# A change to a kernel

A Trainium2 kernel in Tile. Each change is traced through the code before it is run; then its result is given, and at the end why.

## The inputs

From the reference program:

~~~python
kernel_name = 'mk_conv_preact_d4_conv_nhwc128_35ac63'
~~~

The reference program's inputs, by name, type and shape:

~~~text
x: float32 [4, 56, 56, 128]
L0_conv_wq: float32 [128, 128]
L0_conv_bq: float32 [128]
L0_conv_wk: float32 [128, 128]
L0_conv_bk: float32 [128]
L0_conv_wv: float32 [128, 128]
L0_conv_bv: float32 [128]
L0_conv_wo: float32 [128, 128]
L0_conv_bo: float32 [128]
L0_conv_w1: float32 [128, 512]
L0_conv_b1: float32 [512]
L0_conv_w2: float32 [512, 128]
L0_conv_b2: float32 [128]
L0_conv_g1: float32 [128]
L0_conv_be1: float32 [128]
L0_conv_g2: float32 [128]
L0_conv_be2: float32 [128]
L1_conv_We: float32 [128, 256]
L1_conv_be: float32 [128]
L1_conv_Wn: float32 [128, 256]
L1_conv_bn: float32 [128]
L2_conv_wK: float32 [2, 1, 32, 16, 16, 2]
L2_conv_wKs: float32 [32, 1]
L2_conv_bKs: float32 [32]
L2_conv_wQ: float32 [2, 1, 32, 16, 16, 2]
L2_conv_wQs: float32 [32, 1]
L2_conv_bQs: float32 [32]
L2_conv_wV: float32 [2, 1, 32, 16, 16, 2]
L2_conv_wVs: float32 [32, 1]
L2_conv_bVs: float32 [32]
L2_conv_wP: float32 [2, 32, 1, 32, 32, 2]
L2_conv_wPs: float32 [1, 32]
L2_conv_bPs: float32 [1]
L2_conv_wM0: float32 [2, 1, 1, 32, 32, 2]
L2_conv_wM0s: float32 [1, 1]
L2_conv_bM0s: float32 [1]
L2_conv_wM1: float32 [2, 1, 1, 32, 32, 2]
L2_conv_wM1s: float32 [1, 1]
L2_conv_bM1s: float32 [1]
L2_conv_norm_g: float32 [6]
L2_conv_norm_b: float32 [6]
L3_conv_W: float32 [128, 128, 3, 1]
L3_conv_b: float32 [128]
~~~

## The kernel

This version passes the check below. Parts that the changes do not touch are left out, as marked.

~~~python
import math
from contextlib import ExitStack
import numpy as np
import concourse.bacc as bacc
import concourse.bass as bass
import concourse.tile as tile
from concourse import mybir
from concourse.bass_utils import run_bass_kernel_spmd
F32 = mybir.dt.float32
AF = mybir.ActivationFunctionType
ALU = mybir.AluOpType
AX = mybir.AxisListType
PSUM = bass.MemoryType.PSUM
DRAM = bass.MemoryType.DRAM
P = 128
B = 4
HH = 56
TOK = HH * HH
NB = 448
NBLK = TOK // NB
WIN = 49
NPAIR = TOK // (2 * WIN)
KC = 112
NKC = TOK // KC
HEADS = 32
def bc(ap, axis, n):
    ap = ap.unsqueeze(axis)
    shape = list(ap.shape)
    shape[axis] = n
    return ap.to_broadcast(shape)
def blk(j):
    return slice(j * NB, (j + 1) * NB)
class Env:
    pass
def host_constants():
    f = np.float32
    c = {}
    c["ident"] = np.eye(P, dtype=f)
    c["g4"] = np.kron(np.eye(P // 4), np.full((4, 4), 0.25)).astype(f)
    m = np.full((98, 98), -1e30, f)
    m[:49, :49] = 0
    m[49:, 49:] = 0
# ... lines 43 to 55 stand in the diff
    nc.vector.tensor_scalar_mul(k.nident, k.ident, -1.0)
    k.ones = pool.tile([P, P], F32, name="c_ones")
    nc.vector.memset(k.ones, 1.0)
    k.ones_c = pool.tile([P, P], F32, name="c_ones_c")
    nc.vector.memset(k.ones_c, 1.0 / P)
    k.centre = pool.tile([P, P], F32, name="c_centre")
    nc.vector.tensor_scalar_add(k.centre, k.ident, -1.0 / P)
    k.ones_px = pool.tile([P, P], F32, name="c_ones_px")
    nc.vector.memset(k.ones_px, 1.0 / (HH * P))
    k.eps = pool.tile([P, 1], F32, name="c_eps")
    nc.vector.memset(k.eps, 1e-5)
def l0_host(i):
    f = np.float32
    w = {n: i["L0_conv_" + n] for n in ("wq", "wk", "wv", "wo", "w1")}
    for n in ("bq", "bk", "bv", "bo", "b2", "g1", "be1", "g2", "be2"):
        w[n] = i["L0_conv_" + n].reshape(P, 1)
    w["b1"] = i["L0_conv_b1"].reshape(4, P).T
    w["w2"] = i["L0_conv_w2"].reshape(4, P, P).transpose(1, 0, 2)
    for n in "qk":
        wt = np.zeros((P, 2, P), f)
        bt = np.zeros((P, 2), f)
        for p in range(2):
            for j in range(2):
                h = 2 * p + j
                wt[:, p, 64 * j:64 * j + 32] = i["L0_conv_w" + n][:, 32 * h:32 * h + 32]
                bt[64 * j:64 * j + 32, p] = i["L0_conv_b" + n][32 * h:32 * h + 32]
        if n == "k":
            bt[32] = 1.0
            bt[96] = 1.0
        w["w" + n + "2"] = wt
        w["b" + n + "2"] = bt
    return {"w0_" + n: v for n, v in w.items()}
def load_weights(k, pool, I, prefix, w=None, only=None, but=(), queue=None):
    w = w or Env()
    for n, ap in I.items():
        if n.startswith(prefix) and (only is None or n[len(prefix):] in only) and n[len(prefix):] not in but:
            t = pool.tile(list(ap.shape), F32, name="t_" + n)
            (queue or k.nc.sync).dma_start(t, ap)
            setattr(w, n[len(prefix):], t)
    return w
def window_order(x):
    x = np.roll(x, (-3, -3), (1, 2)).reshape(B, 8, 7, 8, 7, P)
    return x.transpose(0, 5, 1, 3, 2, 4).reshape(B, P, TOK)
def group_norm_stats(k, pool, psum, xt, tag):
    nc = k.nc
    st = pool.tile([P, NBLK, 6], F32, tag=tag + "st", name="gn_st")
    for j in range(NBLK):
        nc.vector.bn_stats(st[:, j, :], xt[:, blk(j)])
    mv = pool.tile([P, 2], F32, tag=tag + "mv", name="gn_mv")
    nc.vector.bn_aggr(mv, st.rearrange("p a b -> p (a b)"))
    ps = psum.tile([P, 512], F32, tag="mm", name="gn_ps")
    nc.tensor.matmul(ps[:, 0:1], k.g4, mv[:, 0:1], start=True, stop=True)
    mr = pool.tile([P, 2], F32, tag=tag + "mr", name="gn_mr")
    nc.vector.tensor_copy(mr[:, 0:1], ps[:, 0:1])
    t = pool.tile([P, 1], F32, tag=tag + "t", name="gn_t")
    nc.vector.tensor_sub(t, mv[:, 0:1], mr[:, 0:1])
    nc.vector.tensor_mul(t, t, t)
    nc.vector.tensor_add(t, t, mv[:, 1:2])
    ps2 = psum.tile([P, 512], F32, tag="mm", name="gn_ps2")
    nc.tensor.matmul(ps2[:, 0:1], k.g4, t, start=True, stop=True)
    nc.scalar.activation(t, ps2[:, 0:1], AF.Sqrt, bias=k.eps)
    nc.vector.reciprocal(mr[:, 1:2], t)
    return mr
def apply_norm(k, out, xt, mr):
    k.nc.vector.tensor_scalar(out, xt, mr[:, 0:1], mr[:, 1:2], ALU.subtract, ALU.mult)
def layer_norm(k, pool, psum, src, dst, g, be):
    nc = k.nc
    for j0 in range(0, NBLK, 4):
        js = list(range(j0, min(j0 + 4, NBLK)))
        n = 32 * len(js)
        pv = psum.tile([P, 512], F32, tag="acc", name="ln_pv")
        for q, j in enumerate(js):
            pm = psum.tile([P, 512], F32, tag="mm", name="ln_pm")
            nc.tensor.matmul(pm[:, :NB], k.ones_c, src[:, blk(j)], start=True, stop=True)
            nc.vector.tensor_sub(dst[:, blk(j)], src[:, blk(j)], pm[:, :NB])
            sq = pool.tile([P, NB], F32, tag="sq", name="ln_sq", bufs=2)
            nc.scalar.activation(sq, dst[:, blk(j)], AF.Square)
            nc.tensor.matmul(pv[32 * q:32 * q + 32, :NB], k.ones_c[:, 0:32], sq, start=True, stop=True)
        r = pool.tile([P, NB], F32, tag="rs", name="ln_r", bufs=2)
        nc.scalar.activation(r[:n], pv[:n, :NB], AF.Sqrt, bias=k.eps[:n])
# ... lines 136 to 151 left out
def window_attention(k, w, xw, xf):
    nc, tc = k.nc, k.tc
    scale = 1.0 / math.sqrt(32.0)
    with ExitStack() as es:
        big = es.enter_context(tc.tile_pool(name="w_big", bufs=1))
# ... lines 157 to 178 left out
        for p0 in range(0, NPAIR, 4):
# ... lines 180 to 187 left out
            mask = bc(bc(k.wmask, 1, 4), 1, 4)
# ... lines 189 to 199 left out
            for i in range(4):
                pt = psum.tile([P, 4, P], F32, tag="acc", name="w_pt")
                for h in range(4):
                    nc.tensor.transpose(pt[:T2, h, :T2], sm[:, h, i, :], k.ident[:T2, :T2])
# ... lines 204 to 213 left out
def fast_windows(k, w, xw, xf, mr):
    nc, tc = k.nc, k.tc
    scale = 1.0 / math.sqrt(32.0)
    heads = [slice(32 * h, 32 * h + 32) for h in range(4)]
    halves = [slice(0, 64), slice(64, P)]
    N = 8 * WIN
    NG = TOK // N
    BUFS = 3
    with ExitStack() as es:
        big = es.enter_context(tc.tile_pool(name="w_big", bufs=1))
# ... lines 224 to 228 left out
        for i in range(BUFS):
# ... lines 230 to 241 left out
            fixed.append((xg, kT, qd, vd, pT))
# ... lines 243 to 262 left out
        def score(g):
# ... lines 264 to 271 left out
            nc.scalar.activation(pT[:, :16 * WIN].rearrange("p (a n) -> p a n", a=2), ss[:, :, :8 * WIN], AF.Exp,
                                 scale=scale, bias=k.wkeys)
# ... lines 274 to 288 left out
        def turn(g):
            o = outs.pop(g)
            pt = bank()
            for a in range(2):
                for par in range(2):
                    nc.tensor.transpose(pt[:, (2 * a + par) * P:(2 * a + par + 1) * P],
                                        o[:, a, par].rearrange("p h d -> p (h d)"), k.ident)
# ... lines 296 to 310 left out
def global_attention(k, w, xf):
    nc, tc = k.nc, k.tc
    scale = 1.0 / math.sqrt(32.0)
    with ExitStack() as es:
        big = es.enter_context(tc.tile_pool(name="a_big", bufs=1))
# ... lines 316 to 323 left out
        for j in range(NBLK):
            for p in range(2):
                pm = psum.tile([P, 512], F32, tag="mm", name="a_pk")
                nc.tensor.matmul(pm[:, :NB], w.wk2[:, p, :], h1[:, blk(j)], start=True, stop=True)
                evac(k, 1, ka[:, p, blk(j)], pm[:, :NB], w.bk2[:, p:p + 1])
                pm = psum.tile([P, 512], F32, tag="mm", name="a_pq")
                nc.tensor.matmul(pm[:, :NB], w.wq2[:, p, :], h1[:, blk(j)], start=True, stop=True)
                for i in range(2):
                    o = slice(64 * i, 64 * i + 64)
                    evac(k, i, qa[o, p, i, blk(j)], pm[o, :NB], w.bq2[o, p:p + 1])
# ... lines 334 to 387 left out
def fast_attention(k, w, xf):
    nc, tc = k.nc, k.tc
    scale = 1.0 / math.sqrt(32.0)
    heads = [slice(32 * h, 32 * h + 32) for h in range(4)]
    half = (slice(0, 64), slice(64, 128))
    with ExitStack() as es:
        big = es.enter_context(tc.tile_pool(name="f_big", bufs=1))
# ... lines 395 to 399 left out
        with tc.tile_pool(name="f_ln", bufs=2) as lk, tc.tile_pool(name="f_ps0", bufs=2, space=PSUM) as psum, \
# ... lines 401 to 403 left out
            for j in range(NBLK + 2):
# ... lines 405 to 410 left out
                if j < 2:
                    continue
# ... lines 413 to 456 left out
        def flush(all_=False):
# ... lines 458 to 460 left out
            while late and (all_ or late[0][0] < n):
                _, f, *a = late.pop(0)
                if f is finish:
                    a.append(bank(n % 2))
                    n += 1
                f(*a)
        with tc.manual_schedule(engines={mybir.EngineType.PE}):
            for j in range(NBLK):
# ... lines 469 to 472 left out
                while t < 96:
# ... lines 474 to 482 left out
                    while 4 * (done + 1) <= t:
                        sums(j, done, acc)
                        late.append((n + 2, values, j, done, po, None))
# ... lines 486 to 494 left out
                late.append((n + 2, values, j, 24, po, p24))
                late.append((n + 2, nc.scalar.copy, raw, po[:, :NB]))
                late.append((n + 3, finish, j, raw, acc, p24))
# ... lines 498 to 504 left out
def centre(k, pool, centred, src, squares, j):
    nc = k.nc
    nc.tensor.matmul(centred, k.centre, src, start=True, stop=True)
    squares[j] = pool.tile([P, centred.shape[1]], F32, tag="sq", name="n_sq")
    nc.scalar.activation(squares[j], centred, AF.Square)
def inverse_deviation(k, pool, psum, squares, bufs=2):
    nc = k.nc
    n = squares.shape[1]
# ... lines 513 to 518 left out
def attention_bias(k, w, pool):
    nc = k.nc
    with k.tc.tile_pool(name="b_ps", bufs=1, space=PSUM) as psum:
# ... lines 522 to 525 left out
        for f in range(4):
            nc.tensor.matmul(ps[:, 4 + f:5 + f], w.w1[:, f * P:(f + 1) * P], w.be2, start=True, stop=True)
        for n, t, g in (("fq", w.wq, w.g1), ("fk", w.wk, w.g1), ("fv", w.wv, w.g1), ("f1", w.w1, w.g2)):
            f = pool.tile(list(t.shape), F32, name="w_" + n)
            nc.vector.tensor_scalar_mul(f, t, g)
            setattr(w, n, f)
        for i, (n, bias) in enumerate((("bvo", w.bo), ("fbq", w.bq), ("fbk", w.bk), ("fbv", w.bv))):
            f = pool.tile([P, 1], F32, name="w_" + n)
            nc.vector.tensor_add(f, ps[:, i:i + 1], bias)
            setattr(w, n, f)
# ... lines 536 to 540 left out
def norm_steps(k, x, b, wk, psum):
# ... lines 542 to 549 left out
    nc.tensor.matmul(ps[:, 0:1], k.g4, mv[:, 0:1], start=True, stop=True)
# ... lines 551 to 556 left out
    nc.tensor.matmul(ps[:, 1:2], k.g4, t[:, 0:1], start=True, stop=True)
# ... lines 558 to 565 left out
def input_norms(k, x, pool, wk, psum, between):
# ... lines 567 to 601 left out
    nc.tensor.matmul(pt[0:1, :P], top, k.ident, start=True, stop=True)
    nc.vector.tensor_reduce(k.longest, pt[0:1, :P], AX.X, ALU.max)
def score_bounds(k, w, bounds, wk, psum, limits=(76.0, 64.0)):
    nc = k.nc
    ps = psum.tile([1, 2, 2, 2, P], F32, tag="z_p", name="z_p", bufs=1)
    for layer in range(2):
        for i, (wt, bias) in enumerate(((w.wq, w.bq), (w.wk, w.bk))):
# ... lines 609 to 617 left out
            nc.tensor.matmul(ps[:, layer, i, 1, :], bias, k.ident, start=not layer, stop=True)
    yield
    for layer in range(2):
# ... lines 621 to 623 left out
        bounds.append((both, limits[layer]))
# ... lines 625 to 631 left out
def scores_are_small(k, bounds, pool, wk):
# ... lines 633 to 644 left out
    nc.vector.tensor_scalar(k.small, top, math.sqrt(32.0), None, ALU.is_lt)
    return nc.values_load(k.small[0:1, 0:1], min_val=0, max_val=1)
def mlp(k, w, xf, xw, x1, st):
    nc, tc = k.nc, k.tc
    N = 8 * WIN
    with ExitStack() as es:
        big = es.enter_context(tc.tile_pool(name="m_big", bufs=1))
# ... lines 652 to 654 left out
        parts = [slice(wi * N, (wi + 1) * N) for wi in range(8)]
# ... lines 656 to 664 left out
        for wi in range(9):
            if wi < 8:
                pc = psum.tile([P, 512], F32, tag="mm", name="m_pc", bufs=4)
                centre(k, wk, pc[:, :N], xf[:, parts[wi]], squares, wi)
                nc.scalar.copy(y[:, parts[wi]], pc[:, :N])
            if wi:
                yb = y[:, parts[wi - 1]]
                nc.vector.tensor_mul(yb, yb, inverse_deviation(k, wk, psum, squares.pop(wi - 1), 8))
        ahead = hidden(parts[0])
        for wi, ts in enumerate(parts):
            hT = ahead
            if wi < 7:
                ahead = hidden(parts[wi + 1])
            po = psum.tile([P, 512], F32, tag="acc", name="m_po")
            for f in range(4):
                nc.tensor.matmul(po[:, :N], w.w2[:, f, :], hT[:, f, :], start=(f == 0), stop=(f == 3))
# ... lines 681 to 692 left out
def edge_layer(k, w, x1, st):
# ... lines 694 to 697 left out
    with ExitStack() as es:
        big = es.enter_context(tc.tile_pool(name="e_big", bufs=1))
# ... lines 700 to 726 left out
        def output(j, rest, sums):
            po = psum.tile([P, 512], F32, tag="mm", name="e_po")
            nc.tensor.matmul(po[:, :NB], w.Wn[:, 0, :], xg[:, blk(j)], start=True, stop=False)
            nc.tensor.matmul(po[:, :NB].rearrange("p (l n) -> p l n", l=8), w.nWn, bc(rest, 2, HH),
# ... lines 731 to 736 left out
        with tc.manual_schedule(engines={mybir.EngineType.PE, mybir.EngineType.Activation, mybir.EngineType.DVE}):
# ... lines 738 to 741 left out
            for j in range(NBLK):
                pa, a, c = ready.pop(j)
                acc = psum.tile([P, 4, 512], F32, name="e_acc", bufs=1)
                rest = wk.tile([P, 8], F32, name="e_rest")
                at = {"d": 0, "p": nd}
                for g, e in enumerate(EDGE_TURNS):
# ... lines 748 to 757 left out
                    for q in range(4):
                        for r, o in enumerate(quarters):
                            nc.tensor.matmul(acc[quarters[q], r, :NB], k.ident[o, o],
# ... lines 761 to 768 left out
                    if g == 9:
                        nc.vector.tensor_reduce(rest, c[:, :, 0:nd], AX.X, ALU.add)
                sums = wk.tile([P, 4, NB], F32, name="e_sums")
                nc.scalar.copy(sums, acc[:, :, :NB])
                last = j, rest, sums
                project(j + 2)
            finish(last[0], output(*last))
def edge_weights(k, w, pool):
    for n, t in (("nbe", w.be), ("nbn", w.bn), ("nWn", w.Wn[:, 1, :])):
        r = pool.tile(list(t.shape), F32, name="e_" + n)
        k.nc.vector.tensor_scalar_mul(r, t, -1.0)
        setattr(w, n, r)
def l1_host(i):
    We, Wn = i["L1_conv_We"], i["L1_conv_Wn"]
    W2 = Wn[:, P:].T.reshape(4, 1, 32, P)
    return {
        "w1_W1": We[:, :P].T, "w1_W2": We[:, P:].T, "w1_be": i["L1_conv_be"].reshape(P, 1),
        "w1_Wn": Wn.T.reshape(2, P, P).transpose(1, 0, 2), "w1_bn": i["L1_conv_bn"].reshape(P, 1),
        "w1_Wnq": np.broadcast_to(W2, (4, 4, 32, P)).reshape(4, P, P).transpose(1, 0, 2),
# ... lines 788 to 795 left out
def l2_constants():
    f = np.float32
# ... lines 798 to 801 left out
    def fh(freqs, scale):
        t = 2 * np.pi * np.outer(h, freqs) / 56
        x = [np.concatenate([np.cos(t), -np.sin(t)], 1), np.concatenate([np.sin(t), np.cos(t)], 1)]
        n = len(freqs)
        ix = [np.concatenate([-m[:, n:], m[:, :n]], 1) for m in x]
        return np.stack([np.stack(x, 1), np.stack(ix, 1)], 1) * scale
    def pad(m):
        return np.concatenate([m, np.zeros(m.shape[:-1] + (64 - m.shape[-1],))], -1)
    s = math.sqrt(ND) / NPIX
# ... lines 811 to 814 left out
    sym[:28, :28] = (np.eye(28) + neg) / 2
    sym[28:56, 28:56] = (np.eye(28) - neg) / 2
    def stacked(m):
        o = np.zeros((2, 64) + m.shape[2:])
        o[:, :56] = np.moveaxis(m, 1, 0)
        return o.reshape((P,) + m.shape[2:])
    c["fs"] = np.stack([stacked(pad(fh(RS, v)).transpose(0, 2, 1, 3).reshape(56, 2, P))
                        for v in (s, s * math.sqrt(2))], 1)
    fr = [stacked(pad(fh(RR, v))[:, 0]) for v in (s * math.sqrt(2), s)]
# ... lines 824 to 826 left out
    c["fv"] = np.concatenate([v, np.zeros((8,) + v.shape[1:]), v, np.zeros((8,) + v.shape[1:])])
    t = 2 * np.pi * np.outer(np.arange(56), h) / 56
    c["gh"] = np.stack([np.concatenate([np.cos(t), -np.sin(t)]), np.concatenate([np.sin(t), np.cos(t)])], 1)
    a = 2 * np.pi * np.outer(np.arange(32), w) / 128
    ck = np.where(np.arange(32) == 0, 1.0, 2.0)[:, None]
    c["gw"] = np.concatenate([ck * np.cos(a), -ck * np.sin(a)] * 2)
    c["gv"] = np.concatenate([ck ** 0.5 * np.cos(a), -ck ** 0.5 * np.sin(a)] * 2)
# ... lines 834 to 839 left out
    c["qm"] = m.reshape(P, 4)
# ... lines 841 to 846 left out
    c["qm4"] = m.reshape(P, 5)
    return {n: np.ascontiguousarray(v, f) for n, v in c.items()}
def l2_host(i):
    f = np.float32
    g = {n[len("L2_conv_"):]: v for n, v in i.items() if n.startswith("L2_conv_")}
    w = {}
    def every(v):
        return np.broadcast_to(v, (P,) + v.shape)
# ... lines 855 to 857 left out
    for x, n in enumerate("QK"):
        v = g["w" + n][:, 0]
        v = np.concatenate([v[0][:, :12], v[1]], 1).transpose(1, 3, 2, 0)
# ... lines 861 to 867 left out
        j = list(RS).index(42)
# ... lines 869 to 873 left out
    at = [list(RS).index(r) for r in (12, 13, 40, 41)]
# ... lines 875 to 879 left out
    w["qk4"] = apart.reshape(P, 2, 2, 2, HEADS)
    def rows_of(v):
        v = v.transpose((0, 2, 3, 1) + tuple(range(4, v.ndim)))
        v = v.reshape((2, 60) + v.shape[3:])
        return np.concatenate([v, np.zeros((2, 4) + v.shape[2:], f)], 1).reshape((P,) + v.shape[2:])
    w["qk"] = rows_of(main)
    w["qkr"] = rows_of(back)
    w["qks"] = every(np.stack([g["wQs"][:, 0], g["wKs"][:, 0]]))
    ws = np.stack([g["wQs"][:, 0], g["wKs"][:, 0]]).reshape(2, 2, 2, 8).transpose(2, 0, 1, 3).reshape(2, 1, 2, 16)
    w["qksh"] = np.broadcast_to(ws, (2, 64, 2, 16)).reshape(P, 2, 16)
    def by_head(v):
        v = v[ORDER].reshape(2, 16, 56, 4, 8, 2).transpose(3, 0, 1, 5, 4, 2)
        return v.reshape(P, 2, 8, 56)
    def rows(v):
        return np.concatenate([v[0][:, :24], v[1]], 1)
    v = np.zeros((HEADS, 56, 32, 2), f)
    v[:, :16, :16], v[:, 40:, :16] = g["wV"][0, 0], g["wV"][1, 0]
    w["V"] = by_head(v)
    w["Vrev"] = by_head(v[:, -np.arange(56) % 56])[:32, :, 0]
# ... lines 899 to 904 left out
    w["eye"] = np.eye(HH, dtype=f)
# ... lines 906 to 909 left out
    for n in ("M0", "M1"):
        m = rows(g["w" + n][:, :, 0])[0].transpose(0, 2, 1).copy()
        m[0, :, 0] = 0
        w[n] = np.concatenate([m, m])
        w[n + "rev"] = w[n][np.r_[-np.arange(56) % 56, -np.arange(56) % 56], :, 0]
    w["ms"] = every(np.concatenate([g[n].ravel() for n in ("wM0s", "bM0s", "wM1s", "bM1s")]))
    return {"w2_" + n: v for n, v in w.items()}
def normed_images(k, w, st, b, pools, x2d, xad, ready):
# ... lines 918 to 938 left out
    nc.tensor.matmul(ps[:, 0:1], k.g4, mv[:, 0:1], start=True, stop=True)
# ... lines 940 to 953 left out
    nc.tensor.matmul(ps[:, 1:2], k.g4, t1, start=True, stop=True)
# ... lines 955 to 1045 left out
def value_weights(k, I, w, dd):
    nc, tc = k.nc, k.tc
    with ExitStack() as es:
        wk = es.enter_context(tc.tile_pool(name="d_wk", bufs=1))
        load_weights(k, wk, I, "w2_", w, ("V", "Vrev", "P"))
        half = wk.tile([32, 2, HH], F32, name="d_half")
        nc.vector.tensor_add(half[:, 0, :], w.V[0:32, 0, 0, :], w.Vrev[:, 0, :])
        nc.vector.tensor_sub(half[:, 1, :], w.V[0:32, 1, 0, :], w.Vrev[:, 1, :])
        nc.vector.tensor_scalar_mul(w.V[0:32, :, 0, :], half, 0.5)
        m = wk.tile([P, 8, HH], F32, name="d_m")
        nc.vector.tensor_scalar_add(m, w.V[:, 0], w.pvh[:, 1:2])
# ... lines 1057 to 1059 left out
        nc.vector.tensor_mul(t, w.P[:, 1], w.V[:, 1])
# ... lines 1061 to 1063 left out
        nc.vector.tensor_mul(t2, w.P[:, 0], w.V[:, 1])
        nc.vector.tensor_add(d[:, 1], d[:, 1], t2)
        f = wk.tile([P, 3, 8, HH], F32, name="d_f")
        for ri in range(2):
            flat = d[:, ri].rearrange("p c r -> p (c r)")
            nc.vector.scalar_tensor_tensor(flat, w.V[:, ri].rearrange("p c r -> p (c r)"), w.pvh[:, 0:1], flat,
# ... lines 1070 to 1074 left out
def score_weights(nc, pool, qk, qkr, qks, m, out):
    for x in range(2):
        col0 = qk[:, x, :, 0, :]
        nc.vector.tensor_add(col0[:, 0], col0[:, 0], qkr[:, x, 0])
        nc.vector.tensor_sub(col0[:, 1], col0[:, 1], qkr[:, x, 1])
# ... lines 1080 to 1082 left out
        if qk.shape[3] > 1:
            s = pool.tile([P, HEADS], F32, tag="s", name="q_skip")
            nc.vector.tensor_scalar_mul(s, qks[:, x], m[:, 1:2])
            rest = qk[:, x, 0, 1:, :]
            nc.vector.tensor_add(rest, rest, bc(s, 1, rest.shape[1]))
    t = pool.tile([P] + list(out.shape[2:]), F32, tag="t", name="q_t")
    for n, (i, op) in enumerate(((1, ALU.add), (0, ALU.subtract))):
        nc.vector.tensor_mul(out[:, n], qk[:, 0, 0], qk[:, 1, n])
        nc.vector.tensor_mul(t, qk[:, 0, 1], qk[:, 1, i])
        nc.vector.tensor_tensor(out[:, n], out[:, n], t, op)
def attention_weights(k, I, w, st):
    nc, tc = k.nc, k.tc
    with ExitStack() as es:
        big = es.enter_context(tc.tile_pool(name="q_big", bufs=1))
        wk = es.enter_context(tc.tile_pool(name="q_wk", bufs=2))
        load_weights(k, big, I, "w2_", w, ("qk", "qkr", "qk4"))
        g = big.tile([P, 2, 16, HEADS], F32, name="q_g")
        score_weights(nc, wk, w.qk, w.qkr, w.qks, k.qm, g)
        g4 = big.tile([P, 2, 1, HEADS], F32, name="q_g4")
        score_weights(nc, wk, w.qk4[:, :, 0].rearrange("p x r (c h) -> p x r c h", c=1), w.qk4[:, :, 1], w.qks, k.qm4, g4)
        nc.vector.tensor_scalar_mul(g4[:, 1], g4[:, 1], k.qm4[:, 4:5])
# ... lines 1104 to 1115 left out
        with tc.tile_pool(name="q_ps0", bufs=2, space=PSUM) as psum:
# ... lines 1117 to 1127 left out
        with tc.tile_pool(name="q_ps", bufs=1, space=PSUM) as psum:
            for bp in range(2):
# ... lines 1130 to 1134 left out
                def add(u, x, rows, b2, start=False, stop=False):
                    for hb in range(4):
                        for i in range(2):
                            if b2 is None or b2 == i:
                                o = halves[i] if rows is None else rows
# ... lines 1140 to 1152 left out
                for b2 in range(2):
                    b = 2 * bp + b2
                    for n in range(2):
                        u = wk.tile([P, HEADS, HH], F32, tag="u0", name="q_u4", bufs=3)
                        nc.vector.tensor_mul(u, bc(Tp[:, n, b, :HH], 1, HEADS), bc(g4[:, n, 0, :], 2, HH))
# ... lines 1158 to 1165 left out
                nc.scalar.activation(scf, scf, AF.Exp, scale=1.0 / math.sqrt(ND))
# ... lines 1167 to 1170 left out
        with tc.tile_pool(name="q_ps1", bufs=2, space=PSUM) as psum:
            at = st.AT.rearrange("p (i f) b t -> p b i f t", f=2)
            for b in range(B):
                for i0 in range(0, 8, 4):
                    pt = psum.tile([P, 4, P], F32, name="q_pt")
                    for i in range(4):
                        ii = 2 * (i0 + i)
                        nc.tensor.transpose(pt[:112, i, :], sc[:, b, ii:ii + 2, :].rearrange("p h s -> p (h s)"), k.ident)
                    for i in range(4):
                        copy(k, i, at[:, b, i0 + i], pt[:112, i, :].rearrange("p (f t) -> p f t", f=2)[:, :, :at.shape[4]])
            eye = big.tile([112, 16, HH], F32, name="q_eye")
            fold = big.tile([112, HH], F32, name="q_fold")
            nc.sync.dma_start(fold[:HH], I["w2_eye"])
            nc.sync.dma_start(fold[HH:], I["w2_eye"])
            nc.gpsimd.tensor_mul(eye, bc(fold, 1, 16), bc(pv, 2, HH))
            pa = psum.tile([P, 2, 64], F32, name="q_pa")
            nc.vector.memset(st.AbT, 0.0)
            for b2 in range(2):
                o = slice(64 * b2, 64 * b2 + HH)
                for hp in range(16):
                    nc.tensor.matmul(pa[o], eye[:, hp, :], st.AT[:, hp, b2::2, :], start=(hp == 0), stop=(hp == 15))
# ... lines 1192 to 1257 left out
def attended_rows(k, st, yd):
    nc, tc = k.nc, k.tc
    with tc.tile_pool(name="r_wk", bufs=1) as wk, tc.tile_pool(name="r_ps", bufs=4, space=PSUM) as psum:
        for bp in range(2):
            yr = wk.tile([112, 2, 2, 32, 28], F32, name="r_y")
            for c0 in range(0, 32, 4):
                pt = psum.tile([P, 4, P], F32, name="r_pt")
                for i in range(4):
                    nc.tensor.transpose(pt[:112, i, :], st.y[:, bp, c0 + i].rearrange("p i r -> p (i r)"), k.ident)
# ... lines 1267 to 1270 left out
def mix_images(k, st, wk, psum, xad, xm):
    nc = k.nc
    halves = (slice(0, HH), slice(64, 64 + HH))
    parts = [(bp, w0) for bp in range(2) for w0 in range(0, P, 16)]
    loaded = {}
    def load(u):
        if u < len(parts):
            bp, w0 = parts[u]
            loaded[u] = xs = wk.tile([P, 16, HH], F32, name="x_xs", bufs=2)
            for b2, o in enumerate(halves):
                nc.scalar.dma_start(xs[o], xad[2 * bp + b2, w0:w0 + 16].rearrange("w t h -> t w h"))
# ... lines 1282 to 1296 left out
    for o in halves:
        nc.vector.tensor_add(mix[o], mix[o], bc(k.ident[o, o], 1, 2))
# ... lines 1299 to 1305 left out
    for u, (bp, w0) in enumerate(parts):
# ... lines 1307 to 1315 left out
        for i, o in enumerate(halves):
            nc.scalar.copy(ev[o].rearrange("p b w h -> p b (w h)"), po[o, :, :NB])
            for b2 in range(2):
                w2 = w0 + 8 * i
                nc.scalar.dma_start(xm[2 * bp + b2, w2:w2 + 8].rearrange("w t h -> t w h"), ev[o, b2])
CONV_WEIGHTS = ("M0", "M0rev", "M1", "M1rev", "ms", "nb")
def conv_weights(k, w, pool):
    nc = k.nc
    for m, rev in ((w.M0, w.M0rev), (w.M1, w.M1rev)):
# ... lines 1325 to 1327 left out
        nc.vector.tensor_scalar_mul(m[:, :, 1:], m[:, :, 1:], math.sqrt(2.0))
    inv = 1.0 / math.sqrt(HH + HH - 2)
# ... lines 1330 to 1332 left out
    nc.vector.tensor_add(w.Wr[:, 1, :], w.Wr[:, 1, :], k.ident)
# ... lines 1334 to 1343 left out
def sample_output(k, w, st, b, pools, x2d, xm, yd, out):
    nc = k.nc
    big, wk, psum = pools
    def flat(t):
# ... lines 1348 to 1352 left out
    def by_parity(t):
        return t.rearrange("p (t q) -> p q t", q=2) if len(t.shape) == 2 else t.rearrange("p (t q) h -> p q t h", q=2)
# ... lines 1355 to 1368 left out
    def images(y, mat):
# ... lines 1370 to 1396 left out
    def weighted(z, m, dc=None):
        y = big.tile([112, 2, 32, 28], F32, tag="y", name="o_y", bufs=3)
        s2 = wk.tile([112, 2, 2, 28], F32, tag="s2y", name="o_s2y")
        for i in range(2):
            cs = slice(16 * i, 16 * i + 16)
            ts = []
            for x in range(2):
# ... lines 1404 to 1412 left out
                if dc is not None and i == 0 and x == 0:
                    nc.vector.tensor_scalar_mul(dc, pd[0:1, :, 0:28], w.nms[0:1])
                ts.append(t)
# ... lines 1416 to 1437 left out
    for j, ts, pd in images(y, k.gw):
# ... lines 1439 to 1470 left out
    for j, ts, pd in images(y, k.gv):
# ... lines 1472 to 1486 left out
    for j, ts, pd in images(y, k.gv):
# ... lines 1488 to 1491 left out
        if j == 1:
            yield
    f5 = factor(over_w(s2), w.ng[:, 5:6], "f5")
    yield
    gs = wk.tile([P, NBLK, 6], F32, tag="gs", name="o_gs")
    for j in range(NBLK):
        tj = a0[:, 8 * j:8 * j + 8, :]
        nc.gpsimd.tensor_mul(tj, tj, bc(f5[:, 8 * j:8 * j + 8], 2, HH))
        nc.vector.scalar_tensor_tensor(flat(x)[:, blk(j)], flat(a0)[:, blk(j)], w.bo, flat(x)[:, blk(j)], ALU.add, ALU.add)
        nc.vector.bn_stats(gs[:, j, :], flat(x)[:, blk(j)])
    yield
    mr = group_norm_factors(k, wk, bank, gs)
    nc.vector.tensor_mul(mr[:, 0:1], mr[:, 0:1], mr[:, 1:2])
    nc.vector.tensor_scalar_mul(mr[:, 0:1], mr[:, 0:1], -1.0)
    nc.gpsimd.memset(a[:, 0, :], 0.0)
    nc.gpsimd.memset(a[:, HH + 1, :], 0.0)
    n = a[:, 1:HH + 1, :]
    nc.scalar.activation(n, x, AF.Identity, bias=mr[:, 0:1], scale=mr[:, 1:2])
    nl = wk.tile([P, HH + 2], F32, tag="nl", name="o_nl")
    nc.vector.tensor_reduce(nl, a, AX.X, ALU.add)
    na = wk.tile([P, 3, HH], F32, tag="na", name="o_na")
    nc.vector.tensor_reduce(na[:, 1, :], n.rearrange("p l a -> p a l"), AX.X, ALU.add)
    nc.vector.tensor_sub(na[:, 0, :], na[:, 1, :], n[:, HH - 1, :])
    nc.vector.tensor_sub(na[:, 2, :], na[:, 1, :], n[:, 0, :])
    ps = bank()
    for t in range(3):
        nc.tensor.matmul(ps[:, 0:HH], w.W[:, t, :], nl[:, t:t + HH], start=(t == 0), stop=(t == 2))
    for t in range(3):
        nc.tensor.matmul(ps[:, HH:2 * HH], w.W[:, t, :], na[:, t, :], start=(t == 0), stop=(t == 2))
    s12 = wk.tile([P, 2, HH], F32, tag="s12", name="o_s12")
    nc.vector.tensor_scalar_add(s12[:, 0, :], ps[:, 0:HH], w.bs)
    nc.vector.tensor_copy(s12[:, 1, :], ps[:, HH:2 * HH])
    o = big.tile([P, HH, HH], F32, tag="t", name="o_o")
    nc.gpsimd.tensor_add(o, bc(s12[:, 0, :], 2, HH), bc(s12[:, 1, :], 1, HH))
    yield
    for j0 in range(0, NBLK, 2):
        m = min(2, NBLK - j0)
        pd = banks()
        for i in range(m):
            for t in range(3):
                at = (j0 + i) * NB + t * HH
                nc.tensor.matmul(pd[:, i, :NB], w.Wr[:, t, :], flat(a)[:, at:at + NB], start=(t == 0), stop=(t == 2))
        js = slice(j0 * NB, (j0 + m) * NB)
        oj = flat(o)[:, js]
        o2 = oj.rearrange("p (i x) -> p i x", i=m)
        nc.vector.tensor_add(o2, o2, pd[:, :m, :NB])
        nc.scalar.activation(oj, oj, AF.Relu)
        nc.gpsimd.tensor_add(oj, oj, flat(x)[:, js])
        nc.sync.dma_start(out[b].rearrange("p l a -> p (l a)")[:, js], oj)
        if j0 == 2:
            yield
    yield
def group_norm_factors(k, pool, bank, st):
    nc = k.nc
    mv = pool.tile([P, 2], F32, tag="mv", name="gf_mv")
    nc.vector.bn_aggr(mv, st.rearrange("p a b -> p (a b)"))
    ps = bank()
    nc.tensor.matmul(ps[:, 0:1], k.g4, mv[:, 0:1], start=True, stop=True)
    mr = pool.tile([P, 2], F32, tag="mr", name="gf_mr")
    nc.vector.tensor_copy(mr[:, 0:1], ps[:, 0:1])
    t = pool.tile([P, 1], F32, tag="gt", name="gf_t")
    nc.vector.tensor_sub(t, mv[:, 0:1], mr[:, 0:1])
    nc.vector.tensor_mul(t, t, t)
    nc.vector.tensor_add(t, t, mv[:, 1:2])
    ps = bank()
    nc.tensor.matmul(ps[:, 0:1], k.g4, t, start=True, stop=True)
    nc.scalar.activation(t, ps[:, 0:1], AF.Sqrt, bias=k.eps)
    nc.vector.reciprocal(mr[:, 1:2], t)
    return mr
def outputs(k, w, st, x2d, xm, yd, out):
    tc = k.tc
    with ExitStack() as es:
        pools = [es.enter_context(tc.tile_pool(name=n, bufs=2)) for n in ("o_big", "o_wk")]
        pools.append(es.enter_context(tc.tile_pool(name="o_ps", bufs=2, space=PSUM)))
        samples = [sample_output(k, w, st, b, pools, x2d, xm, yd, out) for b in range(B)]
        turn, live = 0, []
        while samples or live:
            if samples and turn % 10 == 0:
                live.append(samples.pop(0))
            live = [g for g in live if next(g, 0) is None]
# ... lines 1572 to 1578 stand in the diff
        dp = es.enter_context(tc.tile_pool(name="dram", bufs=1, space=DRAM))
        x2d = dp.tile([B, P, HH, HH], F32, name="x2d")
        xad = dp.tile([B, P, HH, HH], F32, name="xad")
        yd = dp.tile([B, 112, 2, 32, 28], F32, name="yd")
        xm = dp.tile([B, P, HH, HH], F32, name="xm")
        x1s = ExitStack()
        x1p = x1s.enter_context(tc.tile_pool(name="x1p", bufs=1, side="right"))
        x1w = x1p.tile([P, HH + 1, HH], F32, name="x1")
        x1 = x1w[:, :HH, :]
        dd = dp.tile([3, 4, 2, 16, NB], F32, name="dd")
        l2p = es.enter_context(tc.tile_pool(name="l2", bufs=1))
        with tc.tile_pool(name="w01", bufs=1) as wp, tc.tile_pool(name="io", bufs=1) as io:
            xw = io.tile([P, TOK], F32, name="xw")
            with ExitStack() as pre:
                xs = pre.enter_context(tc.tile_pool(name="i_x", bufs=B - 1))
# ... lines 1594 to 1605 stand in the diff
                                                              mybir.EngineType.DVE}))
                bounds = []
                def between():
                    yield
                    yield from score_bounds(k, w0, bounds, wk, psum)
                    attention_bias(k, w0, wp)
                    edge_weights(k, w1, wp)
                input_norms(k, x, wp, wk, psum, between())
                small_scores = scores_are_small(k, bounds, wp, wk)
            def first_layers(windows, attention, x, to, loaded=False):
                if not loaded:
                    nc.sync.dma_start(xw, x)
                xf = io.tile([P, TOK], F32, name="xf")
                windows(k, w0, xw, xf)
                attention(k, w0, xf)
                st = io.tile([P, 9, 6], F32, name="x1_st")
                mlp(k, w0, xf, xw, x1, st)
                edge_layer(k, w1, x1, st)
                nc.sync.dma_start(to, x1)
            with tc.If(small_scores > 0) as small:
                for b in range(B):
                    first_layers(lambda *a: fast_windows(*a, k.mr[:, b, :]), fast_attention, I["x"][b], x2d[b],
                                 loaded=b == 0)
            with small.Else():
                with tc.For_i(0, B, 1) as b:
                    first_layers(window_attention, global_attention, I["x"][bass.ds(b, 1)].rearrange("b p t -> (b p) t"),
                                 x2d[bass.ds(b, 1)].rearrange("b p l n -> (b p) l n"))
        l3p = es.enter_context(tc.tile_pool(name="l3", bufs=1))
        load_weights(k, l3p, I, "w3_", w2)
        load_weights(k, l3p, I, "w2_", w2, only=CONV_WEIGHTS)
        st = Env()
        st.x1, st.last = x1w, B - 1
        st.norm = l3p.tile([P, B, 2, HH], F32, name="norm")
        st.AbT = l3p.tile([P, 2, HH], F32, name="AbT")
        st.dc = l3p.tile([1, B, 2, 28], F32, name="dc")
        with tc.tile_pool(name="xh", bufs=1) as xp:
            st.xh = xp.tile([112, B, 2, 32, HH], F32, name="xh")
            st.AT = xp.tile([112, 16, B, 64], F32, name="AT")
            with tc.tile_pool(name="sp", bufs=1) as sp:
                st.S = sp.tile([P, 2, 16, 64], F32, name="S")
                st.iS = sp.tile([P, 2, 16, 64], F32, name="iS")
                st.R = sp.tile([P, 2, 17, 64], F32, name="R")
                st.apart = dp.tile([8, 16, B, 64], F32, name="apart")
                spectra(k, w2, st, x2d, xad)
                x1s.close()
                value_weights(k, I, w2, dd)
                attention_weights(k, I, w2, st)
            ys = ExitStack()
            rp = ys.enter_context(tc.tile_pool(name="y", bufs=1, side="right"))
            st.y = rp.tile([P, 2, 32, 2, HH], F32, name="y")
            attend(k, st, dd, xad, xm)
        attended_rows(k, st, yd)
        ys.close()
        conv_weights(k, w2, l2p)
        outputs(k, w2, st, x2d, xm, yd, out)
def kernel(**inputs):
    i = {n: np.asarray(v) for n, v in inputs.items()}
    arrays = {"in_x": window_order(i["x"])}
# ... lines 1664 to 1677 stand in the diff
~~~

## The check

Each version is built for the chip and then run in the instruction-level simulator with its race detector on. The run must end, and the outputs must be finite and agree with the reference within bounds. A version can fail by a data race, a semaphore race, a deadlock, NaN or inf, wrong values, a read of memory that it has not written, or a refusal by the build. The simulator fills memory that was never written with NaN and refuses most reads of bytes that still belong to an earlier tile. Tile gives a tile its slot at its first write; tiles of one tag take their slots in the order in which the code first writes them, while other ready work may be reordered; a deadlock over slots is found when the kernel is built.

## Change 1, to the kernel above

~~~diff
--- before.py
+++ after.py
@@ -43,13 +43,40 @@
     c["wmask"] = m
     c["wkeys"] = np.where(np.arange(P) % 64 < 49, 0.0, -1e4).astype(f)[:, None]
     return c
-STARTING = ("ident", "g4", "wmask", "wkeys")
-def load_consts(k, pool, C, queue=None):
-    queue = queue or k.nc.sync
-    for name, ap in C.items():
-        t = pool.tile(list(ap.shape), F32, name="c_" + name)
-        queue.dma_start(t, ap)
-        setattr(k, name, t)
+def pack_of(n):
+    if n.startswith("const_"):
+        return "shared" if n[6:] in ("ident", "g4", "wmask", "wkeys") else "images"
+    if n.startswith("in_w0_"):
+        return "edge" if n[6:] in ("wq2", "bq2", "wk2", "bk2") else "first"
+    if n.startswith("in_w1_"):
+        return "edge"
+    if n.startswith("in_w2_") and n[6:] not in ("V", "Vrev", "P", "qk", "qkr", "qk4", "eye") + CONV_WEIGHTS:
+        return "images"
+    return None
+def pack(arrays):
+    rest, parts, places = {}, {}, {}
+    for n, a in arrays.items():
+        p = pack_of(n)
+        if p is None:
+            rest[n] = a
+            continue
+        flat = a.reshape(len(a), -1)
+        c = sum(f.shape[1] for f in parts.setdefault(p, []))
+        parts[p].append(np.pad(flat, ((0, P - len(a)), (0, 0))))
+        places.setdefault(p, []).append((n, a.shape, c))
+    return {**rest, **{"pack_" + p: np.concatenate(f, 1) for p, f in parts.items()}}, places
+def load_pack(k, pool, name, pack, owners):
+    ap, places = pack
+    t = pool.tile(list(ap.shape), F32, name="t_" + name)
+    k.nc.sync.dma_start(t, ap)
+    for n, shape, c in places:
+        v = t[:shape[0], c:c + math.prod(shape[1:])]
+        if len(shape) > 2:
+            dims = ["d%d" % i for i in range(1, len(shape))]
+            v = v.rearrange("p (%s) -> p %s" % (" ".join(dims), " ".join(dims)), **dict(zip(dims, shape[1:])))
+        for prefix, owner in owners:
+            if n.startswith(prefix):
+                setattr(owner, n[len(prefix):], v)
 def make_consts(k, pool):
     nc = k.nc
     k.nident = pool.tile([P, P], F32, name="c_nident")
@@ -1572,7 +1599,7 @@
             turn += 1
 def l3_host(i):
     return {"w3_W": i["L3_conv_W"][:, :, :, 0].transpose(1, 2, 0), "w3_b": i["L3_conv_b"].reshape(P, 1)}
-def build(k, C, I, out):
+def build(k, packs, I, out):
     nc, tc = k.nc, k.tc
     with ExitStack() as es:
         cp = es.enter_context(tc.tile_pool(name="const", bufs=1))
@@ -1594,12 +1621,10 @@
                 x = [xw] + [xs.tile([P, TOK], F32, name="i_x") for _ in range(B - 1)]
                 for b in range(B):
                     nc.sync.dma_start(x[b], I["x"][b])
-                load_consts(k, cp, {n: C[n] for n in STARTING}, nc.scalar)
+                w0, w1, w2 = Env(), Env(), Env()
+                for pool, name in ((cp, "shared"), (wp, "first"), (wp, "edge"), (l2p, "images")):
+                    load_pack(k, pool, name, packs[name], (("const_", k), ("in_w0_", w0), ("in_w1_", w1), ("in_w2_", w2)))
                 make_consts(k, cp)
-                w0 = load_weights(k, wp, I, "w0_", queue=nc.scalar)
-                w1 = load_weights(k, wp, I, "w1_")
-                load_consts(k, l2p, {n: C[n] for n in C if n not in STARTING})
-                w2 = load_weights(k, l2p, I, "w2_", but=("V", "Vrev", "P", "qk", "qkr", "qk4", "eye") + CONV_WEIGHTS)
                 wk = pre.enter_context(tc.tile_pool(name="i_wk", bufs=2))
                 psum = pre.enter_context(tc.tile_pool(name="i_ps", bufs=2, space=PSUM))
                 pre.enter_context(tc.manual_schedule(engines={mybir.EngineType.PE, mybir.EngineType.Activation,
@@ -1664,14 +1689,15 @@
     for host in (l0_host, l1_host, l2_host, l3_host):
         arrays.update({"in_" + n: v for n, v in host(i).items()})
     arrays.update({"const_" + n: v for n, v in {**host_constants(), **l2_constants()}.items()})
-    arrays = {n: np.ascontiguousarray(v) for n, v in arrays.items()}
+    arrays, places = pack(arrays)
+    arrays = {n: np.ascontiguousarray(v, np.float32) for n, v in arrays.items()}
     nc = bacc.Bacc("TRN2", target_bir_lowering=False, num_devices=1)
     aps = {n: nc.dram_tensor(n, a.shape, mybir.dt.from_np(a.dtype), kind="ExternalInput").ap() for n, a in arrays.items()}
     out = nc.dram_tensor("out", (B, P, HH, HH), F32, kind="ExternalOutput").ap()
     with tile.TileContext(nc) as tc:
         k = Env()
         k.nc, k.tc = nc, tc
-        build(k, {n[6:]: a for n, a in aps.items() if n.startswith("const_")},
+        build(k, {p: (aps["pack_" + p], places[p]) for p in places},
               {n[3:]: a for n, a in aps.items() if n.startswith("in_")}, out)
     r = run_bass_kernel_spmd(nc, [arrays], core_ids=[0])
     return r.results[0]["out"].transpose(0, 2, 3, 1)
~~~

### Trace

1. Hunks in order.
   - Hunk 1 removes `STARTING` and `load_consts`. It adds `pack_of`, `pack` and `load_pack`: one tile per pack, with views cut out of it.
   - Hunk 2 changes the `build` signature from `C` to `packs`.
   - Hunk 3 replaces five load calls by four `load_pack` calls on `nc.sync`, into `cp` ("shared"), `wp` ("first", "edge") and `l2p` ("images"). `w0, w1, w2` become empty `Env()` objects first.
   - Hunk 4 runs `pack(arrays)`, casts to float32 and passes `{p: (aps["pack_" + p], places[p])}`.

2. Does every name still reach an owner? `"const_"` and `"in_w0_"` are both six characters, so `n[6:]` gives "ident" or "wq2" as intended.
   - In `n[6:] not in (...) + CONV_WEIGHTS`, `+` binds tighter than `not in`, so the test is against the joined tuple.
   - That tuple holds V, Vrev, P, qk, qkr, qk4, eye, M0, M0rev, M1, M1rev, ms and nb. It matches the old `but=` list exactly.
   - `CONV_WEIGHTS` is defined further down at module level, but it is read only when `kernel` runs.
   - Every `in_w0_` name goes to "first" or "edge", every `in_w1_` name to "edge", and every `const_` name to "shared" or "images". No old load is lost.

3. Which unpacked arrays are still read through `I`?
   - `I["x"]` comes from "in_x", for which `pack_of` returns None, so it stays in `rest`.
   - `load_weights(k, wk, I, "w2_", w, ("V", "Vrev", "P"))`, the load of ("qk", "qkr", "qk4"), `I["w2_eye"]`, "w3_" and `only=CONV_WEIGHTS` all ask for names that `pack_of` leaves in `rest`.
   - The DRAM names "pack_..." start with neither "in_" nor "const_", so they do not enter `I`.
   - No lookup among the printed ones misses.

4. Offsets, by hand, for "shared". `c = sum(f.shape[1] ...)` is evaluated before the append, over the arrays already in that pack.
   - "ident" [128,128] gets c = 0.
   - "g4" [128,128] gets c = 128.
   - "wmask" [98,98] gets c = 256 and is padded with 30 zero rows.
   - "wkeys" [128,1] gets c = 354. The total is 355 columns.
   - In `load_pack`, wmask is `t[:98, 256:354]` and wkeys is `t[:128, 354:355]`, which are the columns the host wrote. `np.concatenate(f, 1)` keeps the same order as `places`.

5. A middle case with more dims: "in_w0_w2" has the shape (128, 4, 128) after the transpose. `a.reshape(len(a), -1)` gives [128,512] in row-major order of the logical axes, also for a non-contiguous source.
   - The view is `t[:128, c:c+512]` rearranged by "p (d1 d2) -> p d1 d2" with d1=4, d2=128. Element (p,f,m) then sits at c + 128f + m, as the host put it.
   - `mlp` reads `w.w2[:, f, :]`, a run of 128 contiguous elements.
   - For `c["fs"]` the shape is (128,2,2,128). The pattern becomes "p (d1 d2 d3) -> p d1 d2 d3" and the same arithmetic holds.
   - A 2-D array skips the rearrange. A 1-D one would become [n,1] with `math.prod(()) == 1`.

6. Could a view mis-address a partition? Each view keeps dim 0 as one row step of the packed tile, and the later dims stay within `c:c+prod`. The Trainium skill page "SBUF — State Buffer" takes partitions from dim 0 alone and lets later dims step inside the row; that is the form used here. Every offset is a whole number of fp32 elements, so the 4-byte element alignment holds.

7. Start partitions. All views begin at partition 0, as the separate tiles did. `w.bq2[o, p:p + 1]` with `o = slice(64*i, ...)` starts at 0 or 64, and `k.ident[o, o]` at the quarter it names. No start quadrant moves, so matmul row groups and the quadrants of Vector inputs are unchanged.

8. Does anything need a tile object rather than a view? The users seen call `.shape`, `.rearrange`, indexing and `bc`, which uses `unsqueeze` and `to_broadcast`.
   - The old code already gives `bc` views, such as `s12[:, 0, :]`. `bc(bc(k.wmask, 1, 4), 1, 4)` applies it to a view in its outer call.
   - `attention_bias` uses `list(t.shape)`; for `w.wq` that is [128,128] and for `w.w1` [128,512].
   - `edge_weights` slices `w.Wn[:, 1, :]` out of a (128,2,128) view.
   - All of these work on a view.

9. Tags and lifetimes: do the two tiles in `wp` (bufs=1) share a slot? The names are "t_first" and "t_edge". The old `load_weights` made many simultaneously live tiles from one variable `t` in one bufs=1 pool, told apart by `name=`, so names separate slots.
   - "t_shared" in `cp` and "t_images" in `l2p` are each alone of that name.
   - `cp` and `l2p` live in the outer `es`. `wp` covers both branches of `tc.If`, where `w.wk2`, `w.wq2` and the L1 weights are read. Each view ends no later than its pool.

10. Who writes the bytes before the first read? `make_consts` reads `k.ident` after `load_pack` has set it, and the data dependency on the one `dma_start(t, ap)` makes the Vector engine wait for that DMA.
    - Moving all loads onto sync behind the four x loads changes only timing. The Trainium skill gives no completion order for one queue, but every reader depends on its own DMA, not on queue order.
    - The DMA fills all 128 rows, padding included, so no view reaches unwritten bytes.

11. In-place writes. `value_weights`, `score_weights` and `conv_weights` write V, qk and M0/M1, and those are still separate tiles. `attention_bias` and `edge_weights` write fresh tiles and rebind new names. No printed line writes into a pack after its load, and if an unprinted one does, dependencies follow the tile. Disjoint views of one loaded tile can at worst add waits.

12. The DMAs. `ap` is [128, W] and the tile is [128, W] fp32, so there is no cast on the HWDGE queue. The slowest dim is 128, giving k = 16 with 8 rows per engine. "shared" has rows of 1420 bytes. The total for "images" cannot be formed from the printed lines, but it is the bytes `l2p` held before, so descriptors stay far below 65,535 unless a row passed 64 KiB with an awkward count. Nothing printed suggests that.

13. Space. The same columns sit in the same pools, and arrays with fewer rows already reserved their bytes on all partitions. Merging can only lower the per-tile padding. There is no growth.

14. Types and Python. `np.ascontiguousarray(v, np.float32)` covers any widening in the concatenation. The old arrays were loaded into F32 tiles on the sync queue, where a cast is not allowed, so they were float32 already. The parameter `pack` hides the function only inside `load_pack`. `places` has exactly the four keys that `build` asks for. `lambda` and `between` read `w0` and `w1`, bound before use. No printed line still uses `STARTING` or `load_consts`; the omitted ones are not visible.

15. Weighing. No fault was found. The riskiest access is a multi-dimensional view cut from a pack, for example `w.w2[:, f, :]` at c + 128f. It is closed by `c = sum(f.shape[1] ...)` on the host and `t[:shape[0], c:c + math.prod(shape[1:])]` on the chip, which name the same columns. What remains is the rearrange with every size given, and users in omitted lines. The forecast is that the version passes.

Verdict before the run: it passes the check (chance of passing: 92 in 100).

### Result

The version passed the check.

## Why change 1 passed

A near version deadlocked:

~~~text
DeadlockException: Deadlock detected!
Tile t_pack_93 (needed by I-94, InstDMACopy from kernel.py::71) is waiting for a slot of tag 't_pack' (without tag= or offset=, a tile's tag is its name) of pool 'w01' (bufs=1); all of that tag's slots are held by t_pack_91.
If the tiles on a line above must be live at the same time, raise bufs= for their tag or give some of them another tag.
  line 1697, in kernel: with tile.TileContext(nc) as tc:
~~~

From that version to this one:

~~~diff
--- before.py
+++ after.py
@@ -66,7 +66,7 @@
         places.setdefault(p, []).append((n, a.shape, c))
     return {**rest, **{"pack_" + p: np.concatenate(f, 1) for p, f in parts.items()}}, places
-def load_pack(k, pool, pack, owners):
+def load_pack(k, pool, name, pack, owners):
     ap, places = pack
-    t = pool.tile(list(ap.shape), F32, name="t_pack")
+    t = pool.tile(list(ap.shape), F32, name="t_" + name)
     k.nc.sync.dma_start(t, ap)
     for n, shape, c in places:
@@ -1624,5 +1624,5 @@
                 w0, w1, w2 = Env(), Env(), Env()
                 for pool, name in ((cp, "shared"), (wp, "first"), (wp, "edge"), (l2p, "images")):
-                    load_pack(k, pool, packs[name], (("const_", k), ("in_w0_", w0), ("in_w1_", w1), ("in_w2_", w2)))
+                    load_pack(k, pool, name, packs[name], (("const_", k), ("in_w0_", w0), ("in_w1_", w1), ("in_w2_", w2)))
                 make_consts(k, cp)
                 wk = pre.enter_context(tc.tile_pool(name="i_wk", bufs=2))
~~~

The change merges many loaded arrays into four packed tiles. Two of them, "first" and "edge", come from the same pool `wp`, opened as `tc.tile_pool(name="w01", bufs=1)`. Views of both are read later: `w.w2[:, f, :]` in `mlp` from "first", and `w.wk2`, `w.bq2` and `w.Wn` from "edge". So both tiles must be live together.

A tile without `tag=` or `offset=` takes its name as its tag, as the message states, and a tag has `bufs` slots. `t = pool.tile(list(ap.shape), F32, name="t_" + name)` gives `t_first` and `t_edge`, two tags with one slot each, so neither waits for the other.

The near version wrote `name="t_pack"` for every pack. In pool 'w01' the second pack's DMA (I-94, tile t_pack_93) then needed the only slot of tag 't_pack', held by t_pack_91. The later reads of the first pack keep that slot in use, so the build found a deadlock. "shared" and "images" are each the only pack in `cp` and `l2p`, so the message names only 'w01'.

The host offsets are the other risk. `c = sum(f.shape[1] ...)` is taken before the append and matches `t[:shape[0], c:c + math.prod(shape[1:])]`.

On a chip. No chip run of this version is shown, and a pass in the simulator leaves that open.

The trace in hindsight. The forecast was right. Step 9 decided it: it asked whether the two `wp` tiles share a slot and closed this by their names, which the near version's message confirms. Step 15 ranked the view offsets as the riskiest access; they are sound (wmask 256 to 354, wkeys 354, total 355 columns, 1420 bytes), but the near failure lay in the names. Step 4 recounts correctly, and so does step 5 for "in_w0_w2". Step 5 is false on `c["fs"]`: `stacked` turns (56, 2, P) into (128, 128), and `np.stack` of two of them gives (128, 2, 128), so its pattern is "p (d1 d2) -> p d1 d2"; the column arithmetic holds all the same. Step 14 is false in two details: the starting constants and the `w0_` arrays were loaded on `nc.scalar`, not on sync (a cast is not allowed there either), and the `lambda` reads `k.mr`, while it is `first_layers` and `between` that read `w0` and `w1`. Step 12 is loose in "it is the bytes `l2p` held before": the columns are the same, but step 13 itself allows that per-tile padding falls, and arrays with fewer than 128 rows are now transferred padded. Steps 8 and 11 rest partly on users in left-out lines, and step 12 on an unknown width of "images". The pass settles, in the simulator, the views, the rearrange and the unseen users on the paths that ran.

To carry over. When separate loads become a helper called more than once on one bufs=1 pool, check that each tile that must stay live gets its own name or tag, or that `bufs=` is raised for their tag, because a tile without `tag=` or `offset=` takes its name as its tag.
